# A change to a kernel

A Trainium2 kernel in Tile for eight cores. Each change is traced through the code before it is run; then its result is given, and at the end why.

## The inputs

From the reference program:

~~~python
kernel_name = 'mk_seq_postln_d1_jaxref_r8_4fed11'
~~~

The reference program's inputs, by name, type and shape, before any split over the cores:

~~~text
L0_attn_x: bfloat16 [4, 512, 256]
L0_attn_W_in: bfloat16 [256, 512]
L0_attn_conv_w: bfloat16 [256, 256, 4]
L0_attn_conv_b: bfloat16 [256]
L0_attn_W_x: bfloat16 [256, 160]
L0_attn_W_dt: bfloat16 [128, 256]
L0_attn_b_dt: bfloat16 [256]
L0_attn_A_log: bfloat16 [256, 16]
L0_attn_D: bfloat16 [256]
L0_attn_W_out: bfloat16 [256, 256]
L0_ffn_w_router: bfloat16 [256]
L0_ffn_wq: bfloat16 [256, 2048]
L0_ffn_bq: bfloat16 [2048]
L0_ffn_wk: bfloat16 [256, 1024]
L0_ffn_bk: bfloat16 [1024]
L0_ffn_wv: bfloat16 [256, 1024]
L0_ffn_bv: bfloat16 [1024]
L0_ffn_wo: bfloat16 [2048, 256]
L0_ffn_w_gate: bfloat16 [256, 1024]
L0_ffn_w_up: bfloat16 [256, 1024]
L0_ffn_w_down: bfloat16 [1024, 256]
L0_ffn_ln1_w: bfloat16 [256]
L0_ffn_ln2_w: bfloat16 [256]
~~~

## The kernel

This version passes the check below.

~~~python
import math
import numpy as np
import concourse.bass as bass
from concourse import mybir
from concourse.libnrt import PhysicalAddress, get_dma_mask_from_physical, logical_to_physical_core_id
F32, F16, BF, U32 = mybir.dt.float32, mybir.dt.float16, mybir.dt.bfloat16, mybir.dt.uint32
A = mybir.AluOpType
AF = mybir.ActivationFunctionType
X = mybir.AxisListType.X
EIGHT = ("core_a", "core_b", "hbm")
def input_shard_spec():
    return {
        "L0_attn_x": (("core_a", "core_b"), None, None),
        "L0_attn_W_dt": (None, "hbm"),
        "L0_attn_b_dt": ("hbm",),
        "L0_attn_A_log": ("hbm", None),
        "L0_attn_D": ("hbm",),
        "L0_ffn_wq": (None, EIGHT),
        "L0_ffn_bq": (EIGHT,),
        "L0_ffn_wk": (None, EIGHT),
        "L0_ffn_bk": (EIGHT,),
        "L0_ffn_wv": (None, EIGHT),
        "L0_ffn_bv": (EIGHT,),
    }
C_I, C_Z, C_IOTA, C_IOTB, C_TCOL, C_BAT, C_I2 = 0, 128, 376, 440, 504, 508, 516
C_END = 580
CH = [(0, 128), (128, 256), (384, 128)]
def _const16():
    p = np.arange(128)
    c = np.zeros((128, C_END), np.float32)
    c[:, C_I:C_I + 128] = np.eye(128)
    c[p, C_Z + 120 + p // 16] = 1.0
    c[:, C_IOTA:C_IOTA + 64] = np.arange(64)[None, :]
    c[:, C_IOTB:C_IOTB + 64] = 511 - 2 * np.arange(64)[None, :]
    c[:, C_TCOL:C_TCOL + 4] = p[:, None] + 128 * np.arange(4)[None, :]
    c[:, C_I2:C_I2 + 64] = (p[:, None] % 64 == np.arange(64)[None, :])
    c[:, C_BAT:C_BAT + 8] = 512 * (np.arange(8) // 2)[None, :]
    return c.astype(np.float16)
def _trig():
    inv = 1.0 / 10000.0 ** (np.arange(0, 128, 2, dtype=np.float32) / np.float32(128))
    ang = np.arange(512, dtype=np.float32)[:, None] * inv.astype(np.float32)
    return np.concatenate([np.cos(ang), np.cos(ang), np.sin(ang), np.sin(ang)], -1).astype(np.float16)
def kernel(tc, ins, outs):
    nc = tc.nc
    ve, sc, pe, gp, sp = nc.vector, nc.scalar, nc.tensor, nc.gpsimd, nc.sync
    out = outs[0][:, :, :].flatten_outer_dims()
    W = {k: ins[k][tuple(slice(None) for _ in ins[k].shape)] for k in ins}
    cst_d = nc.inline_tensor(_const16(), name="cst16")
    eye_d = nc.inline_tensor(np.eye(128, dtype=np.float32), name="eye32")
    trig_d = nc.inline_tensor(_trig(), name="trig16")
    ENG = mybir.EngineType
    with (
        tc.sbuf_pool(name="w", bufs=1) as wp,
        tc.sbuf_pool(name="t", bufs=2) as tp,
        tc.psum_pool(name="ps", bufs=1) as pp,
    ):
        def psum(tag, bufs):
            return pp.tile([128, 512], F32, tag=tag, bufs=bufs, name=f"ps_{tag}")
        def psA():
            return psum("A", 2)
        def psB():
            return psum("B", 4)
        def psO():
            return psum("O", 1)
        def T(shape, dt, name):
            return wp.tile(list(shape), dt, name=name)
        yall0 = T([128, 8, CH[0][1]], F16, "yall0")
        yp = {c: T([128, CH[c][1]], F16, f"yp{c}") for c in (1, 2)}
        ball = [T([128, 8, 128 if n_ == 128 else 256], BF, f"ball{c}") for c, (_, n_) in enumerate(CH)]
        xg = T([128, 8, 130], F16, "xg")
        aall = T([128, 8, 64], BF, "aall")
        fall = T([128, 2, 256], BF, "fall")
        xn = T([128, 4, 256], BF, "xn")
        cw = T([128, 2, 1024], BF, "cw")
        cst = T([128, C_END], F16, "cst")
        win = T([128, 2, 512], BF, "win")
        wx = T([128, 2, 160], BF, "wx")
        wdt = T([128, 128], BF, "wdt")
        wout = T([128, 2, 256], BF, "wout")
        rowsL = T([32, 128], BF, "rowsL")
        alog = T([128, 2, 16], BF, "alog")
        cbr = T([128, 256], BF, "cbr")
        bvr = T([128, 128], BF, "bvr")
        dbc = T([128, 128], BF, "dbc")
        I32 = T([128, 128], F32, "I32")
        wrb = T([128, 256], BF, "wrb")
        zz = T([128, 256], F16, "zz")
        ve.memset(zz[:], 0.0)
        bdr2 = T([128, 2, 2, 64], BF, "bdr2")
        ve.memset(cbr[:], 0.0)
        ve.memset(bdr2[:], 0.0)
        ve.memset(bvr[:], 0.0)
        onesr = T([128, 256], F16, "onesr")
        ve.memset(onesr[:], 1.0)
        ve.memset(rowsL[:], 0.0)
        cwv = W["L0_attn_conv_w"].rearrange("(h o) i k -> h o (i k)", h=2)
        xv = W["L0_attn_x"][0].rearrange("(i p) c -> p i c", p=128)
        winv = W["L0_attn_W_in"].rearrange("(h p) c -> p h c", p=128)
        sp.dma_start(out=cst[:, 0:C_I + 128], in_=cst_d[:, 0:C_I + 128])
        sc.dma_start(out=xn[:, 0, :], in_=xv[:, 0, :])
        sc.dma_start(out=cw[:, 0, :], in_=cwv[0])
        sp.dma_start(out=win[:, :, 0:256], in_=winv[:, :, 0:256])
        sp.dma_start(out=cw[:, 1, :], in_=cwv[1])
        sc.preload_act_table_set("natural_log_exp_and_others")
        for j in range(2):
            gp.dma_start(out=alog[64 * j:64 * j + 64], in_=W["L0_attn_A_log"].rearrange("(s p) n -> p s n", p=64))
        gp.dma_start(out=cbr[0:1, :], in_=W["L0_attn_conv_b"][None, :])
        gp.dma_start(out=bdr2[0:1], in_=W["L0_attn_b_dt"].rearrange("(z c) -> z c", z=2)[None, :, None, :].to_broadcast([1, 2, 2, 64]))
        sp.dma_start(out=xn[:, 1:3, :], in_=xv[:, 1:3, :])
        sp.dma_start(out=cst[:, C_I + 128:], in_=cst_d[:, C_I + 128:])
        sp.dma_start(out=wx[:], in_=W["L0_attn_W_x"].rearrange("(h p) c -> p h c", p=128))
        sp.dma_start(out=wdt[:], in_=W["L0_attn_W_dt"][:, :])
        sp.dma_start(out=dbc[:], in_=W["L0_attn_D"][None, :].to_broadcast([128, 128]))
        sp.dma_start(out=xn[:, 3, :], in_=xv[:, 3, :])
        sp.dma_start(out=win[:, :, 256:512], in_=winv[:, :, 256:512])
        sp.dma_start(out=wout[:], in_=W["L0_attn_W_out"].rearrange("(h p) c -> p h c", p=128))
        sp.dma_start(out=I32[:], in_=eye_d[:])
        sp.dma_start(out=wrb[:], in_=W["L0_ffn_w_router"][None, :].to_broadcast([128, 256]))
        row_src = [("L0_ffn_bq", 2), ("L0_ffn_bk", 1), ("L0_ffn_ln1_w", 2), ("L0_ffn_ln2_w", 2), ("L0_ffn_w_router", 2)]
        r0 = {}
        n = 0
        for name, k in row_src:
            r0[name] = n
            sp.dma_start(out=rowsL[n:n + k, :], in_=W[name].rearrange("(k c) -> k c", c=128))
            n += k
        sp.dma_start(out=bvr[0:1, :], in_=W["L0_ffn_bv"][None, :])
        G = T([128, 4, 512], F16, "G")
        sp.dma_start(out=G[:, :, 256:512], in_=trig_d.rearrange("(i p) c -> p i c", p=128))
        wqk = T([128, 2, 3, 128], BF, "wqk")
        wv_ = T([128, 2, 128], BF, "wv_")
        wo = T([128, 16, 256], BF, "wo")
        wg = T([128, 2, 1024], BF, "wg")
        wu = T([128, 2, 1024], BF, "wu")
        wd = T([128, 8, 256], BF, "wd")
        sp.dma_start(out=wqk[:, :, 0:2, :], in_=W["L0_ffn_wq"].rearrange("(h p) (a c) -> p h a c", p=128, a=2))
        sp.dma_start(out=wqk[:, :, 2, :], in_=W["L0_ffn_wk"].rearrange("(h p) c -> p h c", p=128))
        sp.dma_start(out=wv_[:], in_=W["L0_ffn_wv"].rearrange("(h p) c -> p h c", p=128))
        sp.dma_start(out=wo[:], in_=W["L0_ffn_wo"].rearrange("(j p) c -> p j c", p=128))
        sp.dma_start(out=wg[:], in_=W["L0_ffn_w_gate"].rearrange("(h p) c -> p h c", p=128))
        sp.dma_start(out=wu[:], in_=W["L0_ffn_w_up"].rearrange("(h p) c -> p h c", p=128))
        sp.dma_start(out=wd[:], in_=W["L0_ffn_w_down"].rearrange("(j p) c -> p j c", p=128))
        I16 = cst[:, C_I:C_I + 128]
        pid_v = ve.partition_id()
        half_v = ve.snap(pid_v % 2)
        pid_p = pe.partition_id()
        half_p = pe.snap(pid_p % 2)
        oth_p = pe.snap(1 - pid_p % 2)
        bat_p = pe.snap((pid_p // 2) * 2)
        pid_g = gp.partition_id()
        half_g = gp.snap(pid_g % 2)
        def const(v, name):
            t = T([128, 1], F32, name)
            gp.memset(t[:], v)
            return t
        eps5 = const(1e-5, "eps5")
        eps6 = const(1e-6, "eps6")
        epsr = const(1e-11, "epsr")
        epsb = const(2.5e-11, "epsb")
        ones16 = T([128, 128], F16, "ones16")
        gp.memset(ones16[:], 1.0)
        for c in (1, 2):
            gp.memset(yp[c][:], 0.0)
        gp.memset(fall[:], 0.0)
        cT = T([128, 2, 4, 256], F16, "cT")
        cwr = cw[:].rearrange("p h (i k) -> p h i k", k=4)
        E16 = T([128, 2048], F16, "E16")
        EA = T([128, 2048], BF, "EA")
        a32 = T([128, 2, 16], F32, "a32")
        ah = T([128, 2, 16], BF, "ah")
        D2 = T([128, 2, 512], F16, "D2")
        wdt2 = T([128, 2, 2, 64], BF, "wdt2")
        xs = T([128, 2, 512], F16, "xs")
        wxB = T([128, 2, 2, 128], F16, "wxB")
        diagD = T([128, 128], F16, "diagD")
        xT = T([128, 2, 512], BF, "xT")
        xcp = T([128, 2, 516], F16, "xcp")
        gp.memset(xcp[:, :, 0:3], 0.0)
        u = T([128, 2, 512], F16, "u")
        BC = T([128, 2, 512], F16, "BC")
        du = T([128, 512], F16, "du")
        sr = T([128, 512], F16, "sr")
        dAr = {k: [T([128, k, 512 // k + 2], F32, f"dA{k}_{j}") for j in range(4)] for k in (2, 4)}
        bur = {k: [T([128, k, 512 // k + 2], F16, f"bu{k}_{j}") for j in range(4)] for k in (2, 4)}
        HH = [T([128, 16, n_ + 2], F16, f"HH{c}") for c, (_, n_) in enumerate(CH)]
        st = T([128, 4, 6], F32, "st")
        mv = T([128, 4, 2], F32, "mv")
        ow = T([128, 4], F32, "ow")
        lv = T([128, 3, 4], F32, "lv")
        dl = T([128, 2, 4], F32, "dl")
        sg = T([128, 4], F32, "sg")
        nbg = T([128, 4], F32, "nbg")
        rstd = T([128, 4], F32, "rstd")
        rc = T([128, 2, 4], F32, "rc")
        junk = T([128, 4, 256], F32, "junk")
        score = T([128, 4], F32, "score")
        wrf = T([128, 256], F32, "wrf")
        sw = T([128, 1], F32, "sw")
        PX = T([128, 4, 32], F16, "PX")
        vecs = T([128, 32], F32, "vecs")
        vrot = T([128, 32], F32, "vrot")
        wrot = T([128, 2, 3, 128], BF, "wrot")
        rrot = T([32, 128], BF, "rrot")
        wrc = T([128, 2], F16, "wrc")
        iot = T([128, 2, 32], F16, "iot")
        iot4 = T([128, 4, 32], F16, "iot4")
        cnt = T([128, 4, 2], F32, "cnt")
        scale = 1.0 / math.sqrt(128.0)
        scr = T([128, 4], F16, "scr")
        tcol = T([128, 4], F16, "tcol")
        def vec(name, k=0):
            j = r0[name] + k
            return vecs[:, j:j + 1]
        def v2(ap, n):
            return ap[:, 0:2 * n].rearrange("p (h t) -> p h t", h=2)
        def evict(eng, dst, src):
            if eng is sc:
                sc.activation(dst, src, AF.Copy)
            else:
                ve.tensor_copy(dst, src)
        def warm(k, n):
            ps = psB()
            for _ in range(k):
                pe.matmul(ps[:, 0:n], zz[:, 0:128], zz[:, 0:n], start=True, stop=True)
        def conv_weights(oh):
            for ih in range(2):
                ps = psB()
                for k in range(4):
                    pe.matmul(ps[:, k * 128:(k + 1) * 128], cwr[:, oh, ih * 128:(ih + 1) * 128, k], I16, start=True, stop=True)
                evict(sc if ih == 0 else ve, cT[:, ih, :, oh * 128:(oh + 1) * 128], ps[:].rearrange("p (k o) -> p k o", k=4))
        def f1(c, eng, bank=psA):
            t0, n = CH[c]
            ps = bank()
            for h in range(2):
                for i in range(n // 128):
                    pe.matmul(ps[:, h * n + i * 128:h * n + (i + 1) * 128], xn[:, t0 // 128 + i, h * 128:(h + 1) * 128], I16, start=True, stop=True)
            evict(eng, xT[:, :, t0:t0 + n], v2(ps, n))
        def f2(c, bank=psA):
            t0, n = CH[c]
            ps = bank()
            for o in range(2):
                for h in range(2):
                    pe.matmul(ps[:, o * n:(o + 1) * n], win[:, h, o * 128:(o + 1) * 128], xT[:, h, t0:t0 + n], start=(h == 0), stop=(h == 1))
            return lambda eng: evict(eng, xcp[:, :, 3 + t0:3 + t0 + n], v2(ps, n))
        def conv_mms(c, ps):
            t0, n = CH[c]
            for o in range(2):
                first = True
                for h in range(2):
                    for k in range(4):
                        pe.matmul(ps[:, o * n:(o + 1) * n], cT[:, h, k, o * 128:(o + 1) * 128], xcp[:, h, t0 + k:t0 + k + n], start=first, stop=False)
                        first = False
                        yield
                pe.matmul(ps[:, o * n:(o + 1) * n], cbr[:, o * 128:(o + 1) * 128], onesr[:, 0:n], start=False, stop=True)
                yield
        def run(gen, k=99):
            for _ in range(k):
                if next(gen, 1):
                    return
        def silu_a(ps, w, tag):
            e = tp.tile([128, w], F32, tag=tag, name=tag)
            sc.activation(e[:], ps[:, 0:w], AF.Exp, scale=-1.0)
            sc.activation(e[:], e[:], AF.Ln, bias=1.0)
            sc.activation(e[:], e[:], AF.Exp, scale=-1.0)
            return e
        def f3u(c, ps, e):
            t0, n = CH[c]
            ve.tensor_tensor(u[:, :, t0:t0 + n], v2(ps, n), v2(e, n), A.mult)
            return lambda: sc.activation(xs[:, :, t0:t0 + n], v2(ps, n), AF.Copy)
        def f4(c, eng):
            t0, n = CH[c]
            sl = slice(t0, t0 + n)
            ps = psA()
            pb = (psB if c == 0 else psA)()[:, 0:2 * n]
            for h in range(2):
                pe.matmul(ps[:, 0:n], wx[:, h, 0:128], u[:, h, sl], start=(h == 0), stop=(h == 1))
            dt = tp.tile([128, 256], F16, tag="dt", name="dt")
            evict(eng, dt[:, 0:n], ps[:, 0:n])
            def bc_mm():
                for z in range(2):
                    for h in range(2):
                        pe.matmul(pb[:, z * n:(z + 1) * n], wxB[:, h, z, :], u[:, h, sl], start=(h == 0), stop=(h == 1))
            def wdt_mm():
                for z in range(2):
                    o = ps[:, z * n:(z + 1) * n]
                    pe.matmul(o, wdt2[:, z].rearrange("p j c -> p (j c)"), dt[:, 0:n], start=True, stop=False)
                    pe.matmul(o, bdr2[:, z].rearrange("p j c -> p (j c)"), onesr[:, 0:n], start=False, stop=True)
            p = tp.tile([128, 512], F32, tag="p", name="p")
            def softplus():
                sp_exp()
                sp_ln()
            def sp_exp():
                sc.activation(p[:, 0:2 * n], ps[:, 0:2 * n], AF.Exp)
            def sp_ln():
                sc.activation(p[:, 0:2 * n], p[:, 0:2 * n], AF.Ln, bias=1.0)
            def bc():
                sc.activation(BC[:, :, sl], pb.rearrange("p (h t) -> p h t", h=2), AF.Copy)
            def fin():
                ve.scalar_tensor_tensor(D2[:, :, sl], v2(p, n), 20.0, v2(ps, n), A.min, A.max)
                for z in range(2):
                    q = slice(64 * z, 64 * z + 64)
                    ve.tensor_tensor(du[q, sl], D2[q, z, sl], u[q, bass.ds(half_v, 1), sl].rearrange("p a t -> p (a t)"), A.mult)
            return bc_mm, wdt_mm, (sp_exp, sp_ln) if c == 1 else softplus, bc, fin
        def gate(t0, n):
            sl = slice(t0, t0 + n)
            ps = psA()
            for h in range(2):
                pe.matmul(ps[:, 0:n], win[:, h, bass.ds(half_p * 128 + 256, 128)], xT[:, h, sl], start=(h == 0), stop=(h == 1))
            e = silu_a(ps, n, f"eg{n}")
            return lambda: ve.tensor_tensor(sr[:, sl], ps[:, 0:n], e[:], A.mult)
        ybank = psum("Y", 1)
        units = []
        for c, (_, n_) in enumerate(CH):
            units += [(c, g, 512 // n_) for g in range(0, 16, 512 // n_)]
        first = {c: min(i for i, w in enumerate(units) if w[0] == c) for c in range(3)}
        pdu = {}
        dub_ = {}
        hcs = {}
        def ring(i):
            c, g0, k = units[i]
            return dAr[k][i % 4], bur[k][i % 4]
        def bcast(i):
            c, g0, k = units[i]
            t0, n = CH[c]
            sl = slice(t0, t0 + n)
            pd, pu = psB(), psB()
            pdu[i] = (pd, pu)
            for j in range(k):
                g = g0 + j
                pe.matmul(pd[:, j * n:(j + 1) * n], EA[:, g * 128:(g + 1) * 128], D2[:, g // 8, sl], start=True, stop=True)
            for j in range(k):
                g = g0 + j
                pe.matmul(pu[:, j * n:(j + 1) * n], E16[:, g * 128:(g + 1) * 128], du[:, sl], start=True, stop=True)
        on_pool = (3, 11)
        direct = (0, 1)
        def dub_act(i):
            pd, pu = pdu[i]
            if i in direct:
                dub_[i] = pu
            else:
                dub = tp.tile([128, 512], F16, tag="dub", bufs=4, name="dub")
                dub_[i] = dub
                sc.activation(dub[:], pu[:], AF.Copy)
        def da_act(i):
            c, g0, k = units[i]
            sc.activation(ring(i)[0][:, :, 2:], pdu[i][0][:].rearrange("p (j t) -> p j t", j=k), AF.Exp)
        def act(i):
            dub_act(i)
            da_act(i)
        def bu(i):
            c, g0, k = units[i]
            t0, n = CH[c]
            (gp if i in on_pool else ve).tensor_tensor(ring(i)[1][:, :, 2:], dub_[i][:].rearrange("p (j t) -> p j t", j=k),
                             BC[:, 0:1, t0:t0 + n].to_broadcast([128, k, n]), A.mult)
        def carry(i):
            c, g0, k = units[i]
            if c:
                gp.tensor_copy(ring(i)[1][:, :, 1], HH[c - 1][:, g0:g0 + k, CH[c - 1][1] + 1])
        def scan(i):
            c, g0, k = units[i]
            f = lambda ap: ap.rearrange("p j t -> p (j t)")
            dA, bu_ = ring(i)
            ve.tensor_tensor_scan(f(HH[c][:, g0:g0 + k, :]), f(dA[:]), f(bu_[:]), 0.0, A.mult, A.add)
        def hc(i, eng=None):
            c, g0, k = units[i]
            t0, n = CH[c]
            h = tp.tile([128, 512], F16, tag="hc", bufs=6, name="hc")
            hcs[i] = h
            (eng or gp).tensor_tensor(h[:].rearrange("p (j t) -> p j t", j=k), HH[c][:, g0:g0 + k, 2:],
                                      BC[:, 1:2, t0:t0 + n].to_broadcast([128, k, n]), A.mult)
        def nsum(i):
            c, g0, k = units[i]
            t0, n = CH[c]
            y = ybank[:, t0:t0 + n]
            if g0 == 0:
                pe.matmul(y, diagD[:], u[:, bass.ds(half_p, 1), t0:t0 + n].rearrange("p a t -> p (a t)"), start=True, stop=False)
            for j in range(k):
                g = g0 + j
                pe.matmul(y, cst[:, C_Z + 120 - 8 * g:C_Z + 248 - 8 * g], hcs[i][:, j * n:(j + 1) * n], start=False, stop=(g == 15))
        def fetch(i):
            bcast(i)
            act(i)
        def prep(i):
            bu(i)
            carry(i)
        def step(i, hc_eng=None, lag=4, ahead=2):
            if ahead and i + ahead < len(units):
                fetch(i + ahead)
                if i + ahead in on_pool:
                    prep(i + ahead)
            if i + 1 < len(units) and i + 1 not in on_pool:
                prep(i + 1)
            if i - lag >= 0:
                nsum(i - lag)
            scan(i)
            hc(i, hc_eng)
        def late_prep():
            ve.reduce_sum(sw[:], wrb[:], axis=X)
            gp.tensor_scalar(sw[:], sw[:], -1.0 / 256, None, A.mult)
            sc.activation(wrf[:], wrb[:], AF.Identity, bias=sw[:])
            gp.tensor_scalar(rrot[:, 0:64], rowsL[:, 64:128], -1.0, 1.0, A.mult, A.mult)
            gp.tensor_copy(rrot[:, 64:128], rowsL[:, 0:64])
            ps = psA()
            pe.matmul(ps[:, 0:32], rowsL[:], I16[0:32, 0:32], start=True, stop=True)
            pe.matmul(ps[:, 32:64], rrot[:], I16[0:32, 0:32], start=True, stop=True)
            sc.activation(vecs[:], ps[:, 0:32], AF.Copy)
            sc.activation(vrot[:], ps[:, 32:64], AF.Copy)
            j = r0["L0_ffn_bq"]
            gp.tensor_scalar(vecs[:, j:j + 2], vecs[:, j:j + 2], scale, None, A.mult)
            gp.tensor_scalar(vrot[:, j:j + 2], vrot[:, j:j + 2], scale, None, A.mult)
            gp.tensor_copy(wrc[:], vecs[:, r0["L0_ffn_w_router"]:r0["L0_ffn_w_router"] + 2])
            for z in range(2):
                gp.tensor_copy(iot[:, z, :], cst[:, bass.ds(half_g * 32 + (C_IOTB if z else C_IOTA), 32)])
            gp.tensor_tensor(tcol[:], cst[:, C_TCOL:C_TCOL + 4], cst[:, bass.ds(C_BAT + pid_g, 1)].to_broadcast([128, 4]), A.add)
            for t in range(4):
                gp.tensor_copy(iot4[:, t, :], iot[:, 0 if t in (0, 3) else 1, :])
        def late_prep2():
            sc.activation(wrot[:, :, :, 0:64], wqk[:, :, :, 64:128], AF.Copy, scale=-1.0)
            sc.activation(wrot[:, :, :, 64:128], wqk[:, :, :, 0:64], AF.Copy)
        shared = [yall0[:], yp[1][:], yp[2][:], ball[0][:], ball[1][:], ball[2][:], xg[:], aall[:], fall[:]]
        with tc.collective(replica_groups=[list(range(8))], sems=9, shared_outs=shared) as cc:
            S = cc.sems
            def p2p(body):
                for arm in tc.SwitchCoreId([ENG.Pool], n=256):
                    r = arm.logical % 8
                    par = arm.node_id_4 & 1
                    def send(dst, src, to, sem):
                        pd = logical_to_physical_core_id(arm.logical - r + to, par, trn_type="TRN2")
                        pa = PhysicalAddress.from_phys(pd)
                        cc.remote_dma(dst, src, remote_sem=sem, pid=pa.pnc, routing_id=pa.rid,
                                      dma_engine_mask=get_dma_mask_from_physical(arm.pa.phys, pd))
                    def inc(frm):
                        ps_ = logical_to_physical_core_id(arm.logical - r + frm, par, trn_type="TRN2")
                        return bin(get_dma_mask_from_physical(ps_, arm.pa.phys)).count("1")
                    body(r, send, inc)
            def make_yg(c):
                t0, n = CH[c]
                yg = T([128, n], F16, f"yg{c}")
                ve.tensor_tensor(yg[:], ybank[:, t0:t0 + n], sr[:, t0:t0 + n], A.mult)
                return yg
            def send_y0():
                yg = make_yg(0)
                i = cc.remote_dma_broadcast_einops(yall0[:], yg[:], remote_sem=S[0], repeat="R p f -> S p R f")
                cc.wait_inc(S[0], i, acquire=[yall0[:]])
            def swap_y(c):
                yg = make_yg(c)
                sem = {1: S[1], 2: S[5]}[c]
                def swap(r, send, inc):
                    send(yp[c][:], yg[:], r ^ 1, sem)
                    cc.wait_inc(sem, inc(r ^ 1), acquire=[yp[c][:]])
                p2p(swap)
                return yg
            pso = {}
            def post_pre(c):
                t0, n = CH[c]
                nt = n // 128
                tt = t0 // 128
                ps = psO() if c == 1 else psA()
                pso[c] = ps
                pe.matmul(ps[:, 0:nt * 256], I16, xn[:, tt:tt + nt, :].rearrange("p i f -> p (i f)"), start=True, stop=False)
                for i in range(nt):
                    o = ps[:, i * 256:(i + 1) * 256]
                    for h in range(2):
                        pe.matmul(o[:, h * 128:(h + 1) * 128], xs[:, h, t0 + i * 128:t0 + (i + 1) * 128], I16, start=False, stop=False)
            def post_y0():
                o = pso[0][:, 0:256]
                for h in range(2):
                    pe.matmul(o, yall0[:, bass.ds(bat_p + h, 1), :].rearrange("p a t -> p (a t)"), wout[:, h, :], start=False, stop=(h == 1))
            def post_y(c, y, which, last):
                nt = CH[c][1] // 128
                for i in range(nt):
                    pe.matmul(pso[c][:, i * 256:(i + 1) * 256], y[:, i * 128:(i + 1) * 128],
                              wout[:, bass.ds(which, 1), :].rearrange("p a f -> p (a f)"), start=False, stop=(last and i == nt - 1))
            def tiles(c):
                t0, n = CH[c]
                return [(t0 // 128 + i, pso[c][:, i * 256:(i + 1) * 256]) for i in range(n // 128)]
            def cols(c):
                t0, n = CH[c]
                return slice(t0 // 128, (t0 + n) // 128)
            def moments(c):
                for t, o in tiles(c):
                    ve.bn_stats(st[:, t, :], o)
                for t, o in tiles(c):
                    ve.bn_aggr(mv[:, t, :], st[:, t, :])
            def stats(cs_):
                cs = slice(cols(cs_[0]).start, cols(cs_[-1]).stop)
                sc.activation(lv[:, 0, cs], mv[:, cs, 1], AF.Ln, bias=eps5[:])
                sc.activation(rstd[:, cs], lv[:, 0, cs], AF.Exp, scale=-0.5)
                for c in cs_:
                    for t, o in tiles(c):
                        ve.tensor_tensor_reduce(out=junk[:, t], in0=o, in1=wrf[:], op0=A.mult, op1=A.add,
                                                accum_out=ow[:, t:t + 1], scale=1.0, scalar=0.0)
                ve.tensor_tensor(score[:, cs], ow[:, cs], rstd[:, cs], A.mult)
                sc.activation(lv[:, 1, cs], mv[:, cs, 1], AF.Ln, scale=1.0 + 1e-6, bias=epsr[:])
                sc.activation(sg[:, cs], lv[:, 1, cs], AF.Exp, scale=-0.5)
                ve.scalar_tensor_tensor(nbg[:, cs], mv[:, cs, 0], -1.0, sg[:, cs], A.mult, A.mult)
            def rows(c):
                for t, o in tiles(c):
                    sc.activation(G[:, t, 0:256], o, AF.Identity, scale=sg[:, t:t + 1], bias=nbg[:, t:t + 1])
            def row_factors():
                sc.activation(lv[:, 2, :], mv[:, :, 1], AF.Ln, scale=1.0 + 2.5e-6, bias=epsb[:])
                gp.tensor_tensor(dl[:, 0, :], lv[:, 0, :], lv[:, 1, :], A.subtract)
                gp.tensor_tensor(dl[:, 1, :], lv[:, 2, :], lv[:, 1, :], A.subtract)
                sc.activation(rc[:], dl[:], AF.Exp, scale=-0.5)
            def post_base(c):
                base = tp.tile([128, 2, 256], BF, tag="base", bufs=3, name="base")
                for i, (t, o) in enumerate(tiles(c)):
                    gp.tensor_scalar(base[:, i, :], G[:, t, 0:256], rc[:, 1, t:t + 1], 1.0, A.mult, A.mult)
                if CH[c][1] == 128:
                    mineb = tp.tile([128, 128], BF, tag="minebh", name="minebh")
                    gp.tensor_copy(mineb[:], base[:, 0, bass.ds(half_g * 128, 128)])
                else:
                    mineb = tp.tile([128, 256], BF, tag="mineb", name="mineb")
                    gp.tensor_copy(mineb[:], base[:, bass.ds(half_g, 1), :].rearrange("p a f -> p (a f)"))
                t0, n = CH[c]
                i = cc.remote_dma_broadcast_einops(ball[c][:], mineb[:], remote_sem=S[2 + c], repeat="R p f -> S p R f")
                cc.wait_inc(S[2 + c], i, acquire=[ball[c][:]])
            def store_base(c, after):
                def dma(o, i):
                    d = sp.dma_start(out=o, in_=i)
                    tc.add_manual_dep(d.ins, after.ins.name, mybir.DependencyInfo(mybir.DependencyClass.Sync, mybir.DependencyReason.DATA),
                                      reason="the stores start behind the exchange")
                t0, n = CH[c]
                ov = out.rearrange("(b t) f -> t b f", b=4)
                if n == 128:
                    dma(ov[t0:t0 + 128], ball[c][:].rearrange("p (b h) f -> p b (h f)", b=4))
                else:
                    for h in range(2):
                        dma(ov[t0 + h * 128:t0 + (h + 1) * 128], ball[c][:].rearrange("p (b h) f -> p h b f", b=4)[:, h])
            jk = T([128, 512], BF, "jk")
            jk2 = T([128, 512], BF, "jk2")
            P = T([128, 4, 32], F16, "P")
            rk = T([128, 4], F32, "rk")
            gp.memset(cnt[:], 0.0)
            def spread(bank, t):
                pe.matmul(bank[:, t * 128:(t + 1) * 128], score[:, t:t + 1].to_broadcast([128, 128]), I32[:], start=True, stop=True)
            def count(t, a, b, z):
                if t in (0, 3):
                    ve.tensor_scalar(jk[:, a:b], (psSa if a < 384 else psSc)[:, a:b], score[:, t:t + 1], 0.0, A.is_gt, A.add, accum_out=cnt[:, t, z:z + 1])
                else:
                    sc.activation(jk2[:, a:b], (psSb if a < 384 else psSd)[:, a:b], AF.Sign, scale=-1.0, bias=score[:, t:t + 1], accum_out=cnt[:, t, z:z + 1])
            fin = T([32, 256], BF, "fin")
            idx = T([128, 2], U32, "idx")
            def tail():
                psG, psT, psX = psB(), psB(), psA()
                for k in (2, 3, 0, 1):
                    for t in range(4):
                        dst = psG[:, k * 32:(k + 1) * 32] if k < 2 else psT[:, (k - 2) * 32:(k - 1) * 32]
                        pe.matmul(dst, G[:, t, k * 128:(k + 1) * 128], P[:, t, :], start=(t == 0), stop=(t == 3))
                for t in range(4):
                    pe.matmul(psT[0:32, 64:65], P[:, t, :], tcol[:, t:t + 1], start=(t == 0), stop=(t == 3))
                pay = T([128, 130], F16, "pay")
                gp.memset(pay[:, 128:130], 0.0)
                for h in range(2):
                    ve.tensor_scalar(pay[:, 32 * h:32 * h + 32], psG[:, 32 * h:32 * h + 32], vec("L0_ffn_ln1_w", h), None, A.mult)
                sc.activation(pay[:, 64:128], psT[:, 0:64], AF.Copy)
                sc.activation(pay[0:32, 128:129], psT[0:32, 64:65], AF.Copy)
                i = cc.remote_dma_broadcast_einops(xg[:], pay[:], remote_sem=S[6], repeat="R p f -> S p R f")
                cc.wait_inc(S[6], i, acquire=[xg[:]])
                row_factors()
                post_base(0)
                ve.tensor_tensor(PX[:], P[:], rc[:, 0, :, None].to_broadcast([128, 4, 32]), A.mult)
                warm(5, 256)
                for h in range(2):
                    for t in range(4):
                        pe.matmul(psX[:, h * 32:(h + 1) * 32], G[:, t, h * 128:(h + 1) * 128], PX[:, t, :], start=(t == 0), stop=(t == 3))
                xo = T([128, 2, 32], F16, "xo")
                ve.tensor_copy(xo[:].rearrange("p h t -> p (h t)"), psX[:, 0:64])
                gcol = T([128, 2], F32, "gcol")
                gc16 = T([128, 2], F16, "gc16")
                for q in range(4):
                    gp.tensor_copy(gcol[32 * q:32 * q + 32, :], xg[0:32, bass.ds(q, 2, step=4), 128])
                gp.tensor_copy(gc16[:], gcol[:])
                hT = [xg[:, :, 32 * h:32 * h + 32] for h in range(2)]
                cos = xg[:, :, 64:96]
                sin = xg[:, :, 96:128]
                cs2 = xg[:, :, 64:128].rearrange("p r (z s) -> p z r s", z=2)
                v3 = lambda ap: ap.rearrange("p (r s) -> p r s", r=8)
                v32 = lambda ap: ap.rearrange("p z (r s) -> p z r s", r=8)
                rope = T([128, 3, 256], F16, "rope")
                t1 = T([128, 3, 2, 256], F16, "t1")
                qb = T([128, 2, 2, 256], F16, "qb")
                hcc = T([128, 2, 256], F16, "hcc")
                mask = T([128, 2, 128], F16, "mask")
                gp.tensor_copy(hcc[:].rearrange("p h (r s) -> p h r s", r=8), xg[:, :, 0:64].rearrange("p r (h s) -> p h r s", h=2))
                proj = {}
                psm = psA()
                for a in (2, 0, 1):
                    ps = psB()
                    proj[a] = ps
                    for z, w in ((0, wqk), (1, wrot)):
                        for h in range(2):
                            pe.matmul(v3(ps[:, z * 256:(z + 1) * 256]), w[:, h, a, :], hT[h], start=(h == 0), stop=(h == 1))
                    if a == 0:
                        for j in range(2):
                            pe.matmul(psm[:, j * 128:(j + 1) * 128], gc16[:, j:j + 1].to_broadcast([128, 128]), I16, start=True, stop=True)
                    j = r0["L0_ffn_bq"] + a
                    if a < 2:
                        for z, b in ((0, vecs), (1, vrot)):
                            sc.activation(qb[:, a, z, :], ps[:, z * 256:(z + 1) * 256], AF.Identity, scale=scale, bias=b[:, j:j + 1])
                psv = psB()
                vt = T([128, 2, 128], BF, "vt")
                for i in range(2):
                    for h in range(2):
                        pe.matmul(psv[:, i * 128:(i + 1) * 128], hcc[:, h, i * 128:(i + 1) * 128], wv_[:, h, :], start=(h == 0), stop=False)
                    pe.matmul(psv[:, i * 128:(i + 1) * 128], onesr[:, 0:128], bvr[:], start=False, stop=True)
                sc.activation(vt[:].rearrange("p i f -> p (i f)"), psv[:, 0:256], AF.Copy)
                jk_ = r0["L0_ffn_bk"]
                ve.scalar_tensor_tensor(v3(t1[:, 2, 0, :]), v3(proj[2][:, 0:256]), vecs[:, jk_:jk_ + 1], cos, A.add, A.mult)
                ve.scalar_tensor_tensor(v3(t1[:, 2, 1, :]), v3(proj[2][:, 256:512]), vrot[:, jk_:jk_ + 1], sin, A.add, A.mult)
                ve.tensor_tensor(rope[:, 2, :], t1[:, 2, 0, :], t1[:, 2, 1, :], A.add)
                for a in range(2):
                    ve.tensor_tensor(v32(t1[:, a]), v32(qb[:, a]), cs2, A.mult)
                    if a == 0:
                        for j in range(2):
                            ve.tensor_scalar(mask[:, j, :], psm[:, j * 128:(j + 1) * 128], gcol[:, j:j + 1], -60000.0, A.is_gt, A.mult)
                gp.tensor_copy(idx[:], gcol[:])
                for c in (1, 2):
                    post_base(c)
                nmx = T([128, 4], BF, "nmx")
                pT = T([128, 2, 384], BF, "pT")
                attn = T([128, 8, 2, 32], BF, "attn")
                rs = T([128, 2, 256], F32, "rs")
                k_ = lambda i: rope[:, 2, i * 128:(i + 1) * 128]
                def qk(a):
                    ps = psB()
                    for z in range(2):
                        pe.matmul(ps[:, 0:128], t1[:, a, z, 0:128], k_(0), start=(z == 0), stop=False)
                    pe.matmul(ps[:, 0:128], I16, mask[:, 0, :], start=False, stop=True)
                    for z in range(2):
                        pe.matmul(ps[:, 128:384], t1[:, a, z, 128:256], rope[:, 2, :], start=(z == 0), stop=False)
                    pe.matmul(ps[:, 256:384], I16, mask[:, 1, :], start=False, stop=True)
                    ve.tensor_tensor(rope[:, a, :], t1[:, a, 0, :], t1[:, a, 1, :], A.add)
                    for i, (o, n_) in enumerate(((0, 128), (128, 256))):
                        ve.reduce_max(nmx[:, 2 * a + i:2 * a + i + 1], ps[:, o:o + n_], axis=X, negate=True)
                def kq(a):
                    ps = psB()
                    pe.matmul(ps[:, 0:256], k_(0), rope[:, a, :], start=True, stop=False)
                    pe.matmul(ps[:, 0:128], mask[:, 0, :], I16, start=False, stop=False)
                    pe.matmul(ps[:, 256:384], k_(1), rope[:, a, 128:256], start=False, stop=False)
                    pe.matmul(ps[:, 256:384], mask[:, 1, :], I16, start=False, stop=False)
                    return ps
                def soft(a, ps):
                    for o, qq in ((0, 0), (128, 1), (256, 1)):
                        pe.matmul(ps[:, o:o + 128], nmx[:, 2 * a + qq:2 * a + qq + 1].to_broadcast([128, 128]), I16, start=False, stop=(o == 256))
                    sc.activation(pT[:, a, :], ps[:, 0:384], AF.Exp)
                qk(0)
                qk(1)
                kq0 = kq(0)
                soft(0, kq0)
                kq1 = kq(1)
                soft(1, kq1)
                pv, pss = {}, {}
                for a in range(2):
                    pss[a] = psA()
                    for lhs0, lhs1, ps in ((ones16[:], ones16[:], pss[a]), (vt[:, 0, :], vt[:, 1, :], None)):
                        if ps is None:
                            ps = pv[a] = psB()
                        pe.matmul(ps[:, 0:256], lhs0, pT[:, a, 0:256], start=True, stop=False)
                        pe.matmul(ps[:, 128:256], lhs1, pT[:, a, 256:384], start=False, stop=True)
                    sc.activation(rs[:, a, :], pss[a][:, 0:256], AF.Ln)
                    sc.activation(rs[:, a, :], rs[:, a, :], AF.Exp, scale=-1.0)
                    ve.tensor_tensor(attn[:, :, a, :], pv[a][:, 0:256].rearrange("p (s t) -> p s t", s=8),
                                     rs[:, a, :].rearrange("p (s t) -> p s t", s=8), A.mult)
                i = cc.remote_dma_broadcast_einops(aall[:], attn[:].rearrange("p s a t -> p s (a t)"), remote_sem=S[7], rearrange="R p S f -> S p R f")
                cc.wait_inc(S[7], i, acquire=[aall[:]])
                warm(3, 256)
                psg = psA()
                for h in range(2):
                    pe.matmul(psg[0:32, 256:257], xo[:, h, :], wrc[:, h:h + 1], start=(h == 0), stop=(h == 1))
                for h in range(2):
                    pe.matmul(psg[0:32, h * 128:(h + 1) * 128], xo[:, h, :], I16, start=True, stop=True)
                gc = T([32, 2], F32, "gc")
                sc.activation(gc[:, 0:1], psg[0:32, 256:257], AF.Exp, scale=-1.0)
                sc.activation(gc[:, 0:1], gc[:, 0:1], AF.Ln, bias=1.0)
                sc.activation(gc[:, 0:1], gc[:, 0:1], AF.Exp, scale=-1.0)
                warm(9, 256)
                av = aall[:].rearrange("p r (a t) -> p (r a) t", a=2)
                psx = psB()
                for h in range(2):
                    pe.matmul(psx[:, h * 32:(h + 1) * 32], I16, xo[:, h, :], start=True, stop=False)
                    for j in range(16):
                        pe.matmul(psx[:, h * 32:(h + 1) * 32], wo[:, j, h * 128:(h + 1) * 128], av[:, j, :], start=False, stop=(j == 15))
                x1 = T([128, 64], F16, "x1")
                sq2 = T([128, 64], F16, "sq2")
                sq_ = sc.activation(sq2[:], psx[:, 0:64], AF.Square)
                ve.tensor_copy(x1[:], psx[:, 0:64])
                ps = psA()
                warm(3, 256)
                for h in range(2):
                    pe.matmul(ps[:, 0:32], ones16[:], sq2[:, h * 32:(h + 1) * 32], start=(h == 0), stop=(h == 1))
                warm(5, 256)
                r2 = T([128, 32], F32, "r2")
                sc.activation(r2[:], ps[:, 0:32], AF.Ln, scale=1.0 / 256, bias=eps6[:])
                sc.activation(r2[:], r2[:], AF.Exp, scale=-0.5)
                for c in range(3):
                    store_base(c, sq_)
                xw = T([128, 2, 32], F32, "xw")
                for h in range(2):
                    ve.tensor_scalar(xw[:, h, :], x1[:, h * 32:(h + 1) * 32], vec("L0_ffn_ln2_w", h), None, A.mult)
                h2 = T([128, 2, 32], BF, "h2")
                ve.tensor_tensor(h2[:], xw[:], r2[:, None, :].to_broadcast([128, 2, 32]), A.mult)
                ve.tensor_scalar(gc[:, 1:2], gc[:, 0:1], -1.0, 2.0, A.mult, A.add)
                v0 = T([32, 256], F32, "v0")
                ve.tensor_scalar(v0[:], psg[0:32, 0:256], gc[:, 1:2], None, A.mult)
                pg, pu = psB(), psB()
                for w, ps in ((wg, pg), (wu, pu)):
                    for j in range(8):
                        for h in range(2):
                            pe.matmul(ps[:, j * 32:(j + 1) * 32], w[:, h, j * 128:(j + 1) * 128], h2[:, h, :], start=(h == 0), stop=(h == 1))
                psF = psO()
                Fv = psF[0:32, 0:256]
                for h in range(2):
                    pe.matmul(psF[0:32, h * 128:(h + 1) * 128], x1[:, h * 32:(h + 1) * 32], I16, start=(h == 0), stop=False)
                eg = T([128, 256], F32, "eg")
                sc.activation(eg[:], pg[:, 0:256], AF.Exp, scale=-1.0)
                sc.activation(eg[:], eg[:], AF.Ln, bias=1.0)
                sc.activation(eg[:], eg[:], AF.Exp, scale=-1.0)
                gs = T([128, 256], F32, "gs")
                ve.tensor_copy(gs[:], pg[:, 0:256])
                ag = T([128, 256], F32, "ag")
                ve.tensor_tensor(ag[:], pu[:, 0:256], gs[:], A.mult)
                warm(9, 256)
                actm = T([128, 8, 32], BF, "actm")
                ve.tensor_tensor(actm[:].rearrange("p j t -> p (j t)"), ag[:], eg[:], A.mult)
                for j in range(8):
                    pe.matmul(Fv, actm[:, j, :], wd[:, j, :], start=False, stop=(j == 7))
                vv = T([32, 256], F32, "vv")
                ve.scalar_tensor_tensor(vv[:], Fv, gc[:, 0:1], v0[:], A.mult, A.add)
                fs = T([32, 6], F32, "fs")
                fm = T([32, 2], F32, "fm")
                ve.bn_stats(fs[:], vv[:])
                ve.bn_aggr(fm[:], fs[:])
                fr = T([32, 1], F32, "fr")
                sc.activation(fr[:], fm[:, 1:2], AF.Ln, bias=eps5[0:32, :])
                sc.activation(fr[:], fr[:], AF.Exp, scale=-0.5)
                ve.tensor_scalar(fin[:], vv[:], fm[:, 0:1], fr[:], A.subtract, A.mult)
            def selectors(eng, k, what):
                i3 = I16[:, k * 32:(k + 1) * 32, None].to_broadcast([128, 32, 16])
                for w in what:
                    if w == 2:
                        eng.tensor_copy(E16[:, k * 512:(k + 1) * 512].rearrange("p (a b) -> p a b", b=16), i3)
                    else:
                        i2 = cst[:, C_I2 + (k % 2) * 32:C_I2 + (k % 2) * 32 + 32, None].to_broadcast([128, 32, 16])
                        eng.tensor_tensor(EA[:, k * 512:(k + 1) * 512].rearrange("p (a b) -> p a b", b=16), i2,
                                          ah[:, k // 2:k // 2 + 1, :].to_broadcast([128, 32, 16]), A.mult)
            gp.tensor_copy(scr[:, 1:2], zz[:, bass.ds(half_g, 1)])
            for k in (4, 2):
                for j in range(4):
                    gp.memset(dAr[k][j][:, :, 0:2], 0.0)
                    gp.memset(bur[k][j][:, :, 0:2], 0.0)
            with tc.manual_schedule(engines={ENG.PE, ENG.DVE, ENG.Activation}):
                warm(10, 256)
                psw = psB()
                pe.matmul(psw[:, 0:1], zz[:, 0:128], zz[:, bass.ds(half_p, 1)], start=True, stop=True)
                warm(3, 256)
                ve.tensor_copy(scr[:, 0:1], zz[:, bass.ds(half_v, 1)])
                sc.activation(a32[:], alog[:], AF.Exp)
                f1(0, ve)
                conv_weights(0)
                x0c = f2(0)
                x0c(ve)
                warm(2, 256)
                conv_weights(1)
                f1(1, sc, psB)
                ps0 = psA()
                cv0 = conv_mms(0, ps0)
                run(cv0, 9)
                for j in range(2):
                    ve.tensor_copy(wdt2[:, :, j, :], wdt[:].rearrange("p (z c) -> p z c", z=2))
                ve.tensor_scalar(a32[:], a32[:], 1e30, -1.0, A.min, A.mult)
                ve.tensor_copy(ah[:], a32[:])
                ve.tensor_tensor(ah[64:128], a32[64:128], ah[64:128], A.subtract)
                selectors(gp, 0, (2,))
                for h in range(2):
                    gp.tensor_copy(wxB[:, h].rearrange("p z (a b) -> p z a b", b=16),
                                   wx[:, h, 128:160].rearrange("p (z b) -> p z b", z=2)[:, :, None, :].to_broadcast([128, 2, 8, 16]))
                selectors(gp, 1, (2, 0))
                gp.tensor_tensor(diagD[:], I16, dbc[:], A.mult)
                selectors(gp, 2, (2, 0))
                selectors(gp, 3, (2, 0))
                run(cv0)
                x1c = f2(1, psB)
                e0 = silu_a(ps0, 256, "e256")
                x1c(ve)
                f3u(0, ps0, e0)()
                ps1 = psO()
                cv1 = conv_mms(1, ps1)
                run(cv1, 2)
                bm0, wdt0, sp0, bc0, fin0 = f4(0, ve)
                selectors(ve, 0, (0,))
                run(cv1, 4)
                wdt0()
                sp0()
                bm0()
                bc0()
                fin0()
                run(cv1)
                e1 = tp.tile([128, 512], F32, tag="e512", name="e512")
                sc.activation(e1[:], ps1[:], AF.Exp, scale=-1.0)
                fetch(0)
                bu(0)
                sc.activation(e1[:], e1[:], AF.Ln, bias=1.0)
                sc.activation(e1[:], e1[:], AF.Exp, scale=-1.0)
                fetch(1)
                scan(0)
                hc(0)
                fetch(2)
                x1s = f3u(1, ps1, e1)
                bu(1)
                bu(2)
                bm1, wdt1, sp1, bc1, fin1 = f4(1, sc)
                bm1()
                bc1()
                scan(1)
                hc(1)
                wdt1()
                sp1[0]()
                bcast(3)
                dub_act(3)
                sp1[1]()
                da_act(3)
                x1s()
                scan(2)
                hc(2)
                bu(3)
                fin1()
                scan(3)
                hc(3)
                fetch(4)
                prep(4)
            with tc.manual_schedule(engines={ENG.PE}):
                f1(2, sc)
                fetch(5)
                x2c = f2(2)
                x2c(sc)
                step(4)
                ps2 = psA()
                run(conv_mms(2, ps2))
                e2 = silu_a(ps2, 256, "e256")
                x2s = f3u(2, ps2, e2)
                step(5)
                x2s()
                step(6)
                bm2, wd2, sp2, bc2, fin2 = f4(2, sc)
                bm2()
                step(7)
                wd2()
                sp2()
                bc2()
                fin2()
                step(8)
                g0 = gate(0, 384)
                step(9)
                g0()
                step(10)
                g1 = gate(384, 128)
                send_y0()
                g1()
                step(11, ve)
                fetch(14)
                prep(13)
                scan(12)
                hc(12)
                nsum(8)
                nsum(9)
                fetch(15)
                prep(14)
                scan(13)
                hc(13)
                nsum(10)
                nsum(11)
                yg1 = swap_y(1)
                post_pre(0)
                post_y0()
                nsum(12)
                late_prep()
                late_prep2()
                post_pre(1)
                post_pre(2)
                post_y(1, yg1, half_p, False)
            with tc.manual_schedule(engines={ENG.PE, ENG.DVE, ENG.Activation, ENG.Pool}):
                prep(15)
                scan(14)
                hc(14)
                nsum(13)
                scan(15)
                hc(15, ve)
                moments(0)
                nsum(14)
                nsum(15)
                yg2 = swap_y(2)
                post_y(2, yg2, half_p, False)
                stats((0,))
                post_y(1, yp[1], oth_p, True)
                moments(1)
                rows(0)
                warm(2, 256)
                post_y(2, yp[2], oth_p, True)
                moments(2)
                psSa, psSb, psSc, psSd = psB(), psB(), psB(), psB()
                spread(psSa, 0)
                spread(psSb, 0)
                warm(4, 256)
                stats((1, 2))
                for t in (1, 2):
                    spread(psSa, t)
                for t in (1, 2):
                    spread(psSb, t)
                rows(1)
                spread(psSc, 3)
                spread(psSd, 3)
                count(0, 0, 384, 0)
                count(1, 0, 384, 0)
                count(2, 0, 384, 0)
                count(3, 0, 384, 0)
                count(3, 384, 512, 1)
                count(0, 384, 512, 1)
                warm(8, 256)
                count(1, 384, 512, 1)
                count(2, 384, 512, 1)
                rows(2)
                ve.tensor_tensor(rk[:], cnt[:, :, 0], cnt[:, :, 1], A.add)
                ve.tensor_tensor(P[:], iot4[:], rk[:, :, None].to_broadcast([128, 4, 32]), A.is_equal)
                tail()
            def collect(r, send, inc):
                q = 32 * (r % 4)
                send(fall[q:q + 32, r // 4, :], fin[:], 0, S[8])
                if r == 0:
                    cc.wait_inc(S[8], sum(inc(k) for k in range(8)), acquire=[fall[:]])
            p2p(collect)
        scat = [gp.indirect_dma_start(out[:, :], bass.IndirectOffsetOnAxis(ap=idx[:, j:j + 1], axis=0), fall[:, j, :], None) for j in range(2)]
        tc.declare_no_dep(scat[1].ins, scat[0].ins, reason="the two scatters write different rows")
~~~

## The check

Each version is built for the chip and then run in the instruction-level simulator with its race detector on. The run must end, and the outputs must be finite and agree with the reference within bounds. A version can fail by a data race, a semaphore race, a deadlock, NaN or inf, wrong values, a read of memory that it has not written, or a refusal by the build. The simulator fills memory that was never written with NaN and refuses most reads of bytes that still belong to an earlier tile. Tile gives a tile its slot at its first write; tiles of one tag take their slots in the order in which the code first writes them, while other ready work may be reordered; a deadlock over slots is found when the kernel is built. The race detector takes semaphore waits and drains, with what follows from them, as order. Queue order serves between TensorE's matmuls and transposes, except in the row-tile case below; on another engine it does not order a compute instruction's write after an earlier compute instruction's read, whatever the distance. It also counts as data races, when nothing orders them, two engines on one PSUM bank and 32-partition quadrant, reads included; two matmuls from different row tiles of one tiling mode into one bank and quadrant; and two Pool instructions in which different Q7 cores both read or both write the same 16 partitions, the cores being counted from each operand's start partition. A wait on an engine's compute instruction covers its earlier compute instructions. Most reads of SBUF or PSUM bytes last written under another tensor's name are refused, padding included.

## Change 1, to the kernel above

~~~diff
--- before.py
+++ after.py
@@ -330,7 +330,7 @@
             for j in range(k):
                 g = g0 + j
                 pe.matmul(pu[:, j * n:(j + 1) * n], E16[:, g * 128:(g + 1) * 128], du[:, sl], start=True, stop=True)
-        on_pool = (3, 11)
+        on_pool = (3, 7, 11)
         direct = (0, 1)
         def dub_act(i):
             pd, pu = pdu[i]
@@ -399,7 +399,7 @@
             sc.activation(wrf[:], wrb[:], AF.Identity, bias=sw[:])
             gp.tensor_scalar(rrot[:, 0:64], rowsL[:, 64:128], -1.0, 1.0, A.mult, A.mult)
             gp.tensor_copy(rrot[:, 64:128], rowsL[:, 0:64])
-            ps = psA()
+            ps = psB()
             pe.matmul(ps[:, 0:32], rowsL[:], I16[0:32, 0:32], start=True, stop=True)
             pe.matmul(ps[:, 32:64], rrot[:], I16[0:32, 0:32], start=True, stop=True)
             sc.activation(vecs[:], ps[:, 0:32], AF.Copy)
@@ -873,8 +873,6 @@
                 post_pre(0)
                 post_y0()
                 nsum(12)
-                late_prep()
-                late_prep2()
                 post_pre(1)
                 post_pre(2)
                 post_y(1, yg1, half_p, False)
@@ -882,6 +880,8 @@
                 prep(15)
                 scan(14)
                 hc(14)
+                late_prep()
+                late_prep2()
                 nsum(13)
                 scan(15)
                 hc(15, ve)
~~~

### Trace

1. Hunks, in order.
   - `on_pool` gains 7. Unit 7's `bu` moves from VectorE to Pool, and its `prep` moves one step earlier. It touches `bur[2][3]`, `dub` and `BC`.
   - `late_prep` takes its PSUM tile from tag B (4 slots) instead of A (2 slots).
   - The calls `late_prep()` and `late_prep2()` leave the PE-only ordered block, where they stood after `nsum(12)`.
   - They reappear after `hc(14)` in the block that orders PE, DVE, Activation and Pool.

2. Is unit 7 prepared exactly once? Units 0–3 are chunk 0 with k=4, units 4–11 chunk 1 with k=2, units 12–15 chunk 2 with k=4. `step(5)` with `ahead=2` runs `fetch(7)`, finds 7 in `on_pool` and runs `prep(7)`, then `prep(6)`. `step(6)` runs `fetch(8)`, and `i + 1 not in on_pool` skips 7. `step(7)` preps 8 and runs `scan(7)`. So there is one preparation, traced before its scan. The end cases match: `step(9)` preps 11, `step(10)` skips it, `step(11)` preps 12.

3. Are the operands legal on Pool? The Trainium skill's PSUM page bars GpSimd from PSUM. `direct = (0, 1)` leaves 7 out, so `dub_[7]` is the SBUF F16 tile that `sc.activation(dub[:], pu[:], AF.Copy)` fills. `BC` and `bur` are also SBUF tiles. All start at partition 0, so each core keeps its own 16 partitions. Legal.

4. Does the earlier preparation overwrite a live ring slot? `ring(7)` is `dAr[2][3]`, `bur[2][3]`. Units 4, 5 and 6 use slots 0, 1 and 2, so 7 is the first user after the zeroing memsets; 11 is the next and Tile tracks that reuse. `carry(7)` reads `HH[0][:, 6:8, 129]`, written by `scan(1)` long before. `BC` for chunk 1 comes from `bc1()`. The four-deep `dub` tag keeps its allocation order; each tile is released by its own `bu`, and `bu(7)` needs nothing later than `fetch(7)`. No cycle.

5. Tag A after the move. First writes run: gate 0, gate 1, `post_pre(0)`, `post_pre(2)`; `post_pre(1)` uses O. The two gate tiles are freed by `g0()` and `g1()`, leaving `pso[0]` and `pso[2]` to fill both slots. A third A tile at the new place would wait for `rows(0)`, which follows on ACT. Hunk 2 takes that tile from B, so this suspicion does not arise. `psX` in `tail` comes after `rows(0)`, and `psm` after `rows(2)`.

6. Tag B at the new place. The last four B tiles are `pd`, `pu` of 14 and 15. Their readers are only `dub_act` and `da_act` on ACT, traced before the third block. The new tile therefore gets unit 14's first slot. Its readers are the `vecs` and `vrot` copies. Later `warm` and `psSa` to `psSd` find four slots turning over; the spreads come after those copies in ACT's order. No slot cycle.

7. Can the fixed queues block one another? DVE: `bu(15)`, `scan(14)`, `reduce_sum`, `scan(15)`, `hc(15, ve)`. Pool: `carry(15)`, `hc(14)`, the `sw` scaling, `rrot`, then the `vecs` scaling. ACT: `wrf`, `vecs`, `vrot`, then `wrot`. PE: two matmuls, then `nsum(13)`.
   - `hc(14)` needs `scan(14)`; `sw` needs `reduce_sum`; `wrf` needs `sw`. The matmuls need `rrot`, earlier on Pool; the `vecs` scaling needs ACT, which needs those matmuls.
   - Every edge points backwards in program order. `scan(15)` needs only `bu(15)`, `carry(15)`, its exponentials and the zeroing memsets issued long before.
   - `hc(15)` is the seventh of a six-slot tag and needs `nsum(9)`, already issued in the previous block.

8. Does the cross-core exchange interact? `swap_y(2)` on Pool now has the preparation ahead of it. Its `yg2` needs `nsum(15)`, which needs `hc(15)`, on DVE. No preparation instruction waits for a peer, so each core reaches its send. The semaphores are unchanged.

9. Are consumers still after producers? `wrf` is read in `stats((0,))`, `iot4` in the `P` comparison, and `tcol`, `wrot`, `vecs`, `wrc` in `tail`; all come after the new place. Tile traces dependencies in that order, so neither NaN nor stale data follows.

10. PSUM hazards in the moved tile: both matmuls read partitions 0–31 of `rowsL` and `rrot`, so they share one row tile, in disjoint columns. Each has `start=True` and is a complete group, so clearing bits loses nothing. ACT reads after both, in a bank no other live tile holds. The dynamic slices `half_g * 32` and `C_BAT + pid_g` remain Pool operands, as before.

11. No fault was found. The riskiest access is the late preparation's PSUM tile while `pso[0]` and `pso[2]` are live; `ps = psB()` closes it. The forecast is a pass, with residual doubt over the builder's treatment of the longer Pool order.

Verdict before the run: it passes the check (chance of passing: 88 in 100).

### Result

The version passed the check.

## Why change 1 passed

A near version deadlocked:

~~~text
concourse.bass_interp.DeadlockException: Deadlock detected!
Tile ps_A_1365 (needed by I-1366, InstMatmult from kernel.py::403) is waiting for a slot of tag 'A' of pool 'ps' (bufs=2); all of that tag's slots are held by ps_A_1329, ps_A_1346.
If the tiles on a line above must be live at the same time, raise bufs= for their tag or give some of them another tag.
Core 0, ins I-1367, InstMatmult from kernel.py::404 deadlocked waiting for instruction I-1366, InstMatmult from kernel.py::403 to start in instruction I-1367
Core 0, ins I-1368, InstActivation from kernel.py::405 deadlocked waiting for instruction I-1367, InstMatmult from kernel.py::404 to complete in instruction I-1368
[cut]
~~~

From that version to this one:

~~~diff
--- before.py
+++ after.py
@@ -400,5 +400,5 @@
             gp.tensor_scalar(rrot[:, 0:64], rowsL[:, 64:128], -1.0, 1.0, A.mult, A.mult)
             gp.tensor_copy(rrot[:, 64:128], rowsL[:, 0:64])
-            ps = psA()
+            ps = psB()
             pe.matmul(ps[:, 0:32], rowsL[:], I16[0:32, 0:32], start=True, stop=True)
             pe.matmul(ps[:, 32:64], rrot[:], I16[0:32, 0:32], start=True, stop=True)
~~~

The place most likely to break is the PSUM tile of `late_prep` at its new place. By then `post_pre(0)` and `post_pre(2)` have written `pso[0]` and `pso[2]`, which fill the two slots of tag A. `rows(0)`, which reads `pso[0]`, comes later, and the block fixes the order of PE, DVE, Activation and Pool.

`ps = psB()` keeps this right. The last four tag B tiles before it are `pd` and `pu` of units 14 and 15. Their readers are `dub_act` and `da_act`, traced in the preceding block, so slots come free without anything later.

The near version had `ps = psA()`. Its message says `ps_A_1365`, needed by I-1366, waits while ps_A_1329 and ps_A_1346 hold both slots; by the code these are `pso[0]` and `pso[2]`, the last two tag A tiles written before it. By the line numbers 403 to 405, I-1366 is the first matmul of `late_prep`; I-1367, the second matmul, and I-1368, the `vecs` copy, wait behind it. In ACT's fixed order `rows(0)` stands behind that copy, so no slot is freed.

The rule, from the message and the code: a tile's first write may not need a slot whose release is ordered after it. In the earlier kernel `late_prep` stood before `post_pre(2)`, so tag A held only `pso[0]` beside it.

Moving unit 7's `bu` to Pool is safe: `dub`, `BC` and `bur` are SBUF tiles.

On a chip. No chip run of this version is shown, and a pass in the simulator leaves that open.

The trace in hindsight. The forecast was right. Steps 5 and 6 decided it: both tag A slots are taken, and tag B turns over.

Step 6 is false in "the spreads come after those copies in ACT's order": `spread` issues `pe.matmul`, so its place is in PE's order. The new tile's slot is still freed by the two ACT copies.

Step 7 is false in "`hc(15)` is the seventh of a six-slot tag": units 0 to 15 make it the sixteenth `hc` tile. With six slots it reuses that of unit 9, so its need for `nsum(9)` stands.

Step 6's "unit 14's first slot" is a guess, since slot numbers are not printed. The result settles step 11's doubt about the longer Pool order.

To carry over. When a block that takes a PSUM tile moves into a section with fixed engine order, list the tiles of its tag live there. If they fill the tag's slots, check that at least one is released by instructions ordered before the new tile's first write.
